# Processing the neighbour-max phase of the edge path in groups of up to four blocks

A Trainium2 kernel in raw Bass, reviewed for correctness before it was run.

## The reference

~~~python
import numpy as np
import jax
import jax.numpy as jnp
def _softmax(x, axis=-1):
    return jax.nn.softmax(x, axis=axis)
def _gelu(x):
    return jax.nn.gelu(x, approximate=True)
def _silu(x):
    return jax.nn.silu(x)
def _sigmoid(x):
    return jax.nn.sigmoid(x)
def _layernorm(x, axis=-1, eps=1e-05):
    m = jnp.mean(x, axis=axis, keepdims=True)
    v = jnp.var(x, axis=axis, keepdims=True)
    return (x - m) / jnp.sqrt(v + eps)
def _scatter_add(tgt, idx, src, axis=0):
    return tgt.at[idx].add(src)
def _segment_sum(src, seg, n):
    return jax.ops.segment_sum(src, seg, n)
kernel_name = 'mk_adj_preln_d2_adj_r2_5b7474'
def setup_inputs(seed: int=0):
    np.random.seed(seed)
    _w = jnp.asarray
    def _rec_inputs():
        import jax
        import jax.numpy as jnp
        _gk = jax.random.key(seed)
        x = -0.000929 + 1 * jax.random.normal(jax.random.fold_in(_gk, 1), (4096, 128), jnp.float32)
        _w = (1.0 + jnp.arange(4096, dtype=jnp.float32)) ** (-0.5)
        _w = _w / _w.mean()
        _pij = jnp.clip(0.000976562 * _w[:, None] * _w[None, :], 0.0, 1.0)
        _a = jax.random.uniform(jax.random.fold_in(_gk, 2), (4096, 4096)) < _pij
        adj = _a.astype(jnp.int32)
        return (x, adj)
    x, adj = _rec_inputs()
    def _L0_gnn_setup():
        import jax, jax.numpy as jnp
        import numpy as np
        NEG_INF = -9000000000000000.0
        ALPHA = 0.2
        key = jax.random.key(seed)
        k1, k2, k3, k4 = jax.random.split(key, 4)
        N, F_IN, H, D = (4096, 128, 4, 32)
        h = jax.random.normal(k1, (N, F_IN), dtype=jnp.float32)
        adj = jax.random.randint(k2, (N, N), 0, 2, dtype=jnp.int32)
        W = jax.random.normal(k3, (F_IN, H * D), dtype=jnp.float32) * (1.0 / np.sqrt(F_IN))
        a = jax.random.normal(k4, (1, H, 2 * D), dtype=jnp.float32)
        return {'h': h, 'adj': adj, 'W': W, 'a': a}
    _L0_gnn_all = _L0_gnn_setup()
    _L0_gnn_in = {k: v for k, v in _L0_gnn_all.items() if k in ('W', 'a')}
    del _L0_gnn_all
    def _L1_gnn_setup():
        import jax, jax.numpy as jnp
        import numpy as np
        from jax import lax
        N = 4096
        D = 128
        CHUNK = 128
        key = jax.random.key(seed)
        k1, k2 = jax.random.split(key)
        x = jax.random.normal(k1, (N, D), dtype=jnp.float32)
        adj = jax.random.randint(k2, (N, N), 0, 2, dtype=jnp.int32)
        return {'x': x, 'adj': adj}
    _L1_gnn_all = _L1_gnn_setup()
    _L1_gnn_in = {k: v for k, v in _L1_gnn_all.items() if k in ()}
    del _L1_gnn_all
    return {'x': x, 'adj': adj, 'L0_gnn_W': _L0_gnn_in['W'], 'L0_gnn_a': _L0_gnn_in['a']}
def reference(x, adj, L0_gnn_W, L0_gnn_a):
    import jax
    import jax.numpy as jnp
    def _L0_gnn_ref(h, adj, W, a):
        import jax, jax.numpy as jnp
        import numpy as np
        NEG_INF = -9000000000000000.0
        ALPHA = 0.2
        N = h.shape[0]
        H = a.shape[1]
        D = a.shape[2] // 2
        Wh = (h @ W).reshape(N, H, D)
        a_src = a[0, :, :D]
        a_dst = a[0, :, D:]
        s_src = jnp.einsum('nhd,hd->nh', Wh, a_src)
        s_dst = jnp.einsum('nhd,hd->nh', Wh, a_dst)
        e = s_src[:, None, :] + s_dst[None, :, :]
        e = jnp.where(e >= 0, e, ALPHA * e)
        e = jnp.where(adj[:, :, None] > 0, e, NEG_INF)
        attention = jax.nn.softmax(e, axis=1)
        h_prime = jnp.einsum('ijh,jhd->ihd', attention, Wh)
        return jax.nn.elu(h_prime.reshape(N, H * D))
    def _L1_gnn_ref(x, adj):
        import jax, jax.numpy as jnp
        import numpy as np
        from jax import lax
        N = 4096
        D = 128
        CHUNK = 128
        n, d = x.shape
        neg = jnp.finfo(x.dtype).min
        adj_chunks = adj.reshape(n // CHUNK, CHUNK, n)
        def step(carry, a):
            mask = a != 0
            masked = jnp.where(mask[:, :, None], x[None, :, :], neg)
            m = jnp.max(masked, axis=1)
            has_nbr = jnp.any(mask, axis=1)
            out = jnp.where(has_nbr[:, None], m, jnp.zeros((), x.dtype))
            return (carry, out)
        _, out = lax.scan(step, None, adj_chunks)
        return out.reshape(n, d)
    h = jnp.maximum(_layernorm(x, axis=-1), 0.0)
    x = x + _L0_gnn_ref(h, adj, L0_gnn_W, L0_gnn_a)
    h = jnp.maximum(_layernorm(x, axis=-1), 0.0)
    x = x + _L1_gnn_ref(h, adj)
    return x
_drawn_inputs = setup_inputs
def setup_inputs(seed=0):
    import zlib
    import numpy as np
    out = dict(_drawn_inputs(seed))
    spreads = {}
    factors = {}
    for name, (base, spread) in spreads.items():
        noise = np.random.default_rng([zlib.crc32(name.encode()), seed]).standard_normal(out[name].shape)
        drawn = base * np.exp(spread * noise) if base else spread * noise
        out[name] = jnp.asarray(drawn.astype(out[name].dtype))
    for name, factor in factors.items():
        out[name] = (out[name] * factor).astype(out[name].dtype)
    return out
~~~

## The kernel before

This version passed the check below.

Parts that the change does not touch are left out, as marked.

~~~python
import itertools
from contextlib import ExitStack
import concourse.bass as bass
from concourse import mybir
F32 = mybir.dt.float32
I32 = mybir.dt.int32
I16 = mybir.dt.int16
BF16 = mybir.dt.bfloat16
F16 = mybir.dt.float16
ALU = mybir.AluOpType
ACT = mybir.ActivationFunctionType
AX = mybir.AxisListType.X
P = 128
ALPHA = 0.2
NEG_INF = -9000000000000000.0
EPS = 1e-05
class Chain:
    def __init__(self, eng, sem, base=0):
        self.eng, self.sem, self.base, self.n = eng, sem, base, 0
    def step(self, ins):
        self.n += 1
        ins.then_inc(self.sem, 1)
        self.eng.wait_ge(self.sem, self.base + self.n)
def general_path(nc, x, adj, W, a, out):
    N, D = x.shape
    H = a.shape[1]
    HD = a.shape[2] // 2
    T = N // P
    TG = 4
    NGRP = T // TG
    WX = D + 2 * H
    x_v = x.rearrange("(t p) d -> p t d", p=P)
    out_v = out.rearrange("(t p) d -> p t d", p=P)
    with ExitStack() as top:
        def sb(name, shape, dt=F32):
            return top.enter_context(nc.sbuf_tensor(name, shape, dt))
        ps = top.enter_context(nc.psum_tensor("ps", [P, 8, 512], F32))
# ... lines 38 to 58 left out
        def layernorm(tag, load_x):
            with ExitStack() as ctx:
                def sem(name):
                    return ctx.enter_context(nc.semaphore(f"{tag}_{name}"))
# ... lines 63 to 69 left out
                def _(sp):
                    if load_x:
                        sp.dma_start(wx[:, 0:D], W).then_inc(w_in, 16)
                        sp.dma_start(abc[:, :], a.rearrange("o h k -> o (h k)").broadcast_to([P, 2 * D])).then_inc(w_in, 16)
                        sp.dma_start(xs[:, :, :], x_v).then_inc(x_in, 16)
                @block.gpsimd
                def _(pool):
                    if load_x:
                        nc.gpsimd.memset(ident[:, :], 0.0).then_inc(id0, 1)
                        pool.wait_ge(id0, 1)
                        nc.gpsimd.affine_select(out=ident[:, :], in_=ident[:, :], compare_op=ALU.not_equal, fill=1.0,
                                                base=0, pattern=[[-1, P]], channel_multiplier=1).then_inc(id1, 1)
                G = 8
                NC_ = T // G
# ... lines 84 to 114 left out
                def _(act):
# ... lines 116 to 122 left out
                    for g in range(NGRP):
                        act.wait_ge(tr_done, g + 1)
                        nc.scalar.copy(hT[:, g * 512:(g + 1) * 512], ps[:, g % 2, :]).then_inc(hT_ready, 1)
                        if load_x:
                            act.wait_ge(mm_done, g + 1)
                            nc.scalar.copy(whx[:, g * TG:g * TG + TG, :].rearrange("p (b k) w -> p b (k w)", b=2),
                                           ps[:, 2 + 2 * (g % 2):4 + 2 * (g % 2), 0:2 * WX]).then_inc(whx_ready, 1)
                    if load_x:
                        for h in range(H):
                            for c in range(N // 512):
                                act.wait_ge(mm_done, NGRP + h * (N // 512) + c + 1)
                                nc.scalar.copy(tb[:, h, c * 512:(c + 1) * 512], ps[:, 6 + c % 2, :]).then_inc(whx_ready, 1)
                @block.tensor
                def _(pe):
# ... lines 137 to 139 left out
                    for g in range(NGRP):
# ... lines 141 to 143 left out
                        for k in range(TG):
                            last = nc.tensor.transpose(ps[:, g % 2, k * P:(k + 1) * P], hn[:, g * TG + k, :], ident[:, :])
                        last.then_inc(tr_done, 1)
                        if load_x:
                            pe.wait_ge(hT_ready, g + 1)
# ... lines 149 to 162 left out
        def dense_attention():
            with ExitStack() as ctx:
                def sem(name):
                    return ctx.enter_context(nc.semaphore(f"g0_{name}"))
# ... lines 167 to 170 left out
                C = T // 4
                STEPS = 2 + H * 6 + 4
                @block.sync
                def _(sp):
                    with sp.Fori(0, T) as t:
                        sp.wait_ge(tile_done, t + 1)
                        sp.dma_start(adjt[:, :], adj[bass.ds(t * P, P), :]).then_inc(adj_in, 16)
                @block.vector
                def _(dve):
# ... lines 180 to 207 left out
                def _(act):
                    with act.Fori(0, T) as t:
                        for h in range(H):
# ... lines 211 to 213 left out
                            for c in range(C):
                                n = h * C + c
                                act.wait_ge(pT_done, t * (H * C) + n + 1)
                                nc.scalar.copy(pT[:, n % 2, :], ps[:, n % 2, :]).then_inc(pT_ready, 1)
                        act.wait_ge(elu_in, t + 1)
                        nc.scalar.activation(u[:, D:2 * D], u[:, 0:D], ACT.Exp).then_inc(elu_out, 1)
# ... lines 220 to 243 left out
        def dense_max():
            with ExitStack() as ctx:
                def sem(name):
                    return ctx.enter_context(nc.semaphore(f"g1_{name}"))
                NB = 4
# ... lines 249 to 253 left out
                def _(sp):
                    with sp.Fori(0, N // NB) as i:
                        for b in range(NB):
                            sp.wait_ge(copied, i * NB + NB)
                            sp.dma_start(tb[:, b, :].bitcast(I32), adj[bass.ds(i * NB + b, 1), :].broadcast_to([P, N])).then_inc(mask_in[b], 16)
                    sp.wait_ge(summed, T)
                    sp.dma_start(out_v, hn[:, :, :]).then_inc(out_done, 16)
                    sp.wait_ge(out_done, 16)
                @block.vector
                def _(dve):
                    nc.vector.memset(pooled[:, 0:NB], 0.0).then_inc(copied, NB)
                    dve.wait_ge(copied, NB)
                    with dve.Fori(0, N // NB) as i:
                        for b in range(NB):
# ... lines 268 to 271 left out
                            dve.wait_ge(row_done, i * NB + b + 1)
                        nc.vector.tensor_scalar(outT[:, bass.ds(i * NB, NB)], pooled[:, 0:NB], 1.0, None, ALU.mult).then_inc(copied, NB)
                        dve.wait_ge(copied, i * NB + 2 * NB)
                    for t in range(T):
                        dve.wait_ge(tr_done, t + 1)
                        nc.vector.tensor_tensor(hn[:, t, :], ps[:, t % 4, 0:D], xs[:, t, :], ALU.add).then_inc(summed, 1)
                @block.tensor
                def _(pe):
                    pe.wait_ge(copied, N + NB)
                    for t in range(T):
                        if t >= 4:
                            pe.wait_ge(summed, t - 3)
                        nc.tensor.transpose(ps[:, t % 4, 0:P], outT[:, t * P:(t + 1) * P], ident[:, :]).then_inc(tr_done, 1)
        layernorm("ln0", True)
        dense_attention()
        layernorm("ln1", False)
        dense_max()
ROW_GROUPS = [(0, 4, False), (4, 10, True), (10, 32, True)]
# ... lines 290 to 307 left out
BITS = 8
BIG = 1e30
WORD = 2.0 ** -25
# ... lines 311 to 357 left out
def edge_path(nc, x, adj, W, a, out, top, missed):
    N, D = x.shape
    H = a.shape[1]
    HD = a.shape[2] // 2
    T = N // P
    WX = D + 2 * H
    C = N // BITS
    plan = Plan(T)
    RING = plan.ring
    NV, NB, NBT = plan.n, plan.blocks, plan.nb
    MAXB = max(g[5] for g in plan.units)
    NA = 6
    wh_table = nc.dram_tensor("wh_table", [N, WX], F32).ap()
    h1_table = nc.dram_tensor("h1_table", [N, D], F32).ap()
    def sb(name, shape, dt=F32):
        return top.enter_context(nc.sbuf_tensor(name, shape, dt))
    ps = top.enter_context(nc.psum_tensor("psf", [P, 8, 512], F32))
# ... lines 375 to 385 left out
    keep_table = nc.dram_tensor("keep_table", [NB, P], BF16).ap()
    def edge_attention():
      with ExitStack() as ctx:
        def sbl(name, shape, dt=F32):
            return ctx.enter_context(nc.sbuf_tensor(name, shape, dt))
        def sem(name):
            return ctx.enter_context(nc.semaphore(name))
        U = max(len(b) for b in plan.batches)
        XW = max(len(b) * plan.wide(k) for k, b in enumerate(plan.batches))
        SK = max(sum(u[5] for u in b) * b[0][3] for b in plan.batches)
        UK = max(len(b) * b[0][3] for b in plan.batches)
        SIZE = max(plan.size)
        Rm = sbl("Rm", [P, RING, P], BF16)
        OQ = sbl("OQ", [P, RING, P])
        G = sbl("G", [P, RING, WX])
# ... lines 401 to 416 left out
        X = sbl("X", [P, 2, XW])
# ... lines 418 to 494 left out
        NWH = sum(len(tile_rows(wh_table, t, t + 4)) for t in range(0, T, 4))
        POINTS = 4
        FLAGS = [(0, plan.block0[NBT - 2]), (plan.block0[NBT - 2], NB)]
        POOL_LN = T // 8 - 1
        NCONST = 1 + BITS + 8 + 1
        TAKE = [3, 4, 4, 4, 4, 4, 4, 4]
# ... lines 501 to 513 left out
        def _(sp):
# ... lines 515 to 522 left out
            for c in range(4):
                for ts, rows in tile_rows(x, c * T // 4, (c + 1) * T // 4):
                    sp.dma_start(xs[:, ts, :], rows).then_inc(x_in[c], 16)
                if c in (1, 2):
                    load_adj(c - 1)
# ... lines 528 to 532 left out
            for f, (lo, hi) in enumerate(FLAGS):
# ... lines 534 to 536 left out
                for c in range(lo, hi, 30):
                    d = min(c + 30, hi)
                    sp.dma_start(flags[:, c * P:d * P], line[:, c * P:d * P].broadcast_to([P, (d - c) * P])).then_inc(flags_in, 16)
                    loads += 1
            sp.wait_ge(flags_in, 16 * loads)
        @block.gpsimd
        def _(pool):
            ch = Chain(pool, pchain)
            ch.step(nc.gpsimd.memset(ident[:, :], 0.0))
# ... lines 546 to 568 left out
            nc.gpsimd.affine_select(out=tri[:, :], in_=tri[:, :], compare_op=ALU.not_equal, fill=0.5,
                                    base=0, pattern=[[1, P]], channel_multiplier=-1).then_inc(consts, 1)
            pool.wait_ge(consts, NCONST)
            for c in range(4):
                g = slice(c * T // 4, (c + 1) * T // 4)
                pool.wait_ge(var0_ready, c + 1)
                for t in range(c * T // 4, c * T // 4 + POOL_LN):
                    last = nc.gpsimd.tensor_scalar(hn[:, t, :], xs[:, t, :], agg[:, t, 0:1], 0.0, ALU.subtract, ALU.max)
                last.then_inc(c0_pool, 1)
                nc.gpsimd.tensor_tensor(rstd[:, g], veps[:, g], half[:, g], ALU.pow).then_inc(rstd0_ready, 1)
            for g in range(1, T // 4):
                pool.wait_ge(whx_ready, 4 * g + 4)
                nc.gpsimd.tensor_tensor(whsum, whx[:, 0:4, 0:D] if g == 1 else whsum, whx[:, 4 * g:4 * g + 4, 0:D], ALU.add
                                        ).then_inc(summed, 1)
                pool.wait_ge(summed, g)
            pool.wait_ge(wh_stored, 16 * NWH)
            for k in range(NBT + 3):
                tl = plan.tiles(k - 3)
                if tl:
                    pool.wait_ge(var1_ready, 2 * (k - 3))
                    g = slice(tl[0], tl[-1] + 1)
                    ch.step(nc.gpsimd.tensor_tensor(rstd[:, g], veps[:, g], half[:, g], ALU.pow))
                    nc.gpsimd.tensor_tensor(bias[:, g], bias[:, g], rstd[:, g], ALU.mult).then_inc(rstd1_ready, 1)
                if k < NBT:
                    pool.wait_ge(idx_ready, k + 1)
                    if plan.free_after[k] >= 0:
                        pool.wait_ge(agg_done, plan.tiles(plan.free_after[k])[-1] + 1)
                    for b in range(plan.size[k]):
                        n = plan.block0[k] + b
# ... lines 598 to 601 left out
        def _(act):
# ... lines 603 to 670 left out
            def sums_out(k):
                for j, t in enumerate(plan.tiles(k)):
                    act.wait_ge(agg_done, t + 1)
                    if k - 1 >= 1:
                        act.wait_ge(hp_ready, k - 1)
                    nc.scalar.copy(ag[:, j, :], ps[:, 6 + t % 2, 0:D + H]).then_inc(ag_ready, 1)
            def h1_out(f):
                tl = plan.tiles(f)
# ... lines 679 to 701 left out
            for k in range(NBT + 1):
                if k in (NBT - 2, NBT):
                    f = (k - NBT + 2) // 2
                    act.wait_ge(keep_turned, f + 1)
                    nb = FLAGS[f][1] - FLAGS[f][0]
                    nc.scalar.copy(keepT[0:nb, f, :], ps[0:nb, 0, :].bitcast(BF16)[:, f * P:(f + 1) * P]).then_inc(keep_copied, 1)
                elus(k - 3)
                diagonals(k - 2)
# ... lines 710 to 716 left out
                if k == 1:
                    act.wait_ge(wh_stored, 16 * NWH)
                    act.wait_ge(mean_done, 1)
                    nc.scalar.copy(mwh[:, 0:D], ps[:, 7, 0:D]).then_inc(mean_ready, 1)
                sums_out(k - 2)
                sum_words_to(words_done(k, 2))
# ... lines 723 to 735 left out
        def _(pe):
            def pack(t):
# ... lines 738 to 740 left out
                for k in range(BITS):
# ... lines 742 to 745 left out
                    nc.tensor.matmul(o, packw[:, k, :], bits, start=(k == 0), stop=False)
                nc.tensor.matmul(o, ones_b[:, :], cnum[:, :], start=False, stop=True).then_inc(packed, 1)
            def means():
                pe.wait_ge(summed, T // 4 - 1)
# ... lines 750 to 785 left out
            def offsets(k):
# ... lines 787 to 790 left out
                Xk = X[:, k % 2, 0:nu * plan.wide(k)].rearrange("p (u w) -> p u w", u=nu)
                nc.tensor.matmul(ps[:, 2, 512 - nu:512], tri[:, :], Xk[:, :, K + 1], start=True, stop=True).then_inc(off_done, 1)
            def max_back(k):
                if plan.whole(k):
# ... lines 795 to 804 left out
            def select(k):
                W_ = plan.wide(k)
# ... lines 807 to 852 left out
            def turn_flags(f):
                lo, hi = FLAGS[f]
                pe.wait_ge(keep_ready, f + 1)
                pe.wait_ge(words_summed, T - 1)
                nc.tensor.transpose(ps[0:hi - lo, 0, :].bitcast(BF16)[:, f * P:(f + 1) * P], keep[:, lo:hi], identb[:, :]).then_inc(keep_turned, 1)
            for k in range(NBT + 2):
                if k in (NBT - 2, NBT):
# ... lines 860 to 880 left out
        def _(dve):
            ch = Chain(dve, chain)
            step = ch.step
            V = nc.vector
# ... lines 885 to 894 left out
            def together(*stages):
                stages = list(stages)
                while stages:
                    stages = [st for st in stages if next(st, True) is None]
            def spread(ap, n, k):
                return ap.rearrange("p (b o) -> p b o", o=1).broadcast_to([P, n, k])
            dve.wait_ge(ident_ready, 1)
            for k in range(BITS):
                V.tensor_scalar(packw[:, k, :], ident[:, :], float(1 << (8 + k)), None, ALU.mult).then_inc(packw_ready, 1)
            V.tensor_copy(identb[:, :], ident[:, :]).then_inc(packw_ready, 1)
            dve.wait_ge(w_in, 32)
            ab = abc[:, :].rearrange("p (h s d) -> p h s d", h=H, s=2)
# ... lines 907 to 928 left out
            def take_words(k, j):
                for v in range(0 if k < 0 else taken(k, j - 1), taken(k, j)):
# ... lines 931 to 935 left out
                    for g in range(GR):
                        last = V.max(wd[:, at + g * 8:at + g * 8 + 8], words[:, r, g, :])
                        if g < GR - 1:
                            words_at[b] = mark(last)
                    last.then_inc(words_used, 1)
            def extract(k):
                batch = plan.batches[k]
                nu, K, GR = len(batch), batch[0][3], batch[0][4]
                wdk = wd[:, plan.word_at[plan.unit0[k]]:][:, 0:nu * 8 * GR].rearrange("p (u w) -> p u w", u=nu)
                dve.wait_ge(words_used, plan.unit0[k] + nu)
                yield
                need(words_at[k])
                steps = plan.steps(k)
                if 8 * GR > K:
                    for q in range(K // 8):
                        for u in range(nu):
# ... lines 952 to 962 left out
                    src = wsel[:, 0:nu * K].rearrange("p (u k) -> p u k", u=nu)
                else:
                    src = wdk[:, :, 0:K]
                yield from apart(V.tensor_scalar(wi[:, 0:nu * K].rearrange("p (u k) -> p u k", u=nu), src, 1.0 / WORD, None, ALU.mult))
# ... lines 967 to 972 left out
                for q in range(K // 8):
                    for u in range(nu):
                        c0, c1 = (u * K * BITS, (u + 1) * K * BITS) if not steps else ((u * K + 8 * q) * BITS, (u * K + 8 * q + 8) * BITS)
                        n = mark(V.max(Xk[:, u, 8 * q:8 * q + 8], cnd[:, c0:c1]))
                    if q < K // 8 - 1 and not steps:
                        for u in range(nu):
                            yield
# ... lines 980 to 989 left out
                if steps:
                    cg = part[:, 0:nu * GR].rearrange("p (u g) -> p u g", u=nu)
                    yield from apart(V.tensor_reduce(cg, vk.rearrange("p u (g m) -> p u g m", m=8), AX, ALU.add))
                    mark(V.tensor_scalar(Xk[:, :, K + 3], cg[:, :, 0], -1.0, 8.0, ALU.mult, ALU.add))
                    V.tensor_reduce(Xk[:, :, K + 1], cg, AX, ALU.add).then_inc(x_ready, 1)
                else:
                    V.tensor_reduce(Xk[:, :, K + 1], vk, AX, ALU.add).then_inc(x_ready, 1)
            def rows_of_edges(k):
# ... lines 998 to 1013 left out
                for h in range(3):
                    s_k = s3[:, h, t0:t0 + 1, :].broadcast_to([P, nu, H]) if batch[0][2] > 1 else s3[:, h, t0:t0 + nu, :]
                    mark(V.tensor_copy(Xh[h][:, :, own:wide] if h < 2 else s3b[:, 0:nu, :], s_k))
                need(n)
                dve.wait_ge(off_done, k + 1)
# ... lines 1019 to 1027 left out
                V.tensor_tensor(Xh[1][:, :, 0:own], Xk[:, :, 0:own], Xh[0][:, :, 0:own], ALU.subtract).then_inc(xb_ready, 1)
                for us in ([range(nu)] if nu < 3 else [range(0, nu // 2), range(nu // 2, nu)]):
                    B0 = plan.off[k][us[0]]
                    B1 = plan.off[k][us[-1]] + batch[us[-1]][5]
# ... lines 1032 to 1035 left out
            def edges(k):
# ... lines 1037 to 1042 left out
                sel = ps[:, 2, 0:S * wide].rearrange("p (b w) -> p b w", b=S)
                n = mark(V.tensor_copy(meta[:, bl, :], sel[:, :, K:K + 3]))
                mark(V.tensor_copy(sq[:, at, :], sel[:, :, wide - H:wide]))
                yield
                need(n)
                for B, run in itertools.groupby(range(nu), lambda u: batch[u][5]):
                    run = list(run)
                    nr, b0 = len(run), plan.block0[k] + plan.off[k][run[0]]
                    ub = slice(b0, b0 + nr * B)
                    n = mark(V.tensor_tensor(kq[:, ub].rearrange("p (u b) -> p u b", u=nr),
                                             qpos[:, 0:B].rearrange("p (o b) -> p o b", o=1).broadcast_to([P, nr, B]),
                                             meta[:, ub, 0].rearrange("p (u b) -> p u b", u=nr), ALU.subtract))
                yield
                need(n)
# ... lines 1057 to 1065 left out
                yield from apart(V.tensor_tensor(eqk, slots[:, 0:K].rearrange("p (o k) -> p o k", o=1).broadcast_to([P, S, K]),
                                     spread(slot, S, K), ALU.is_equal))
                V.tensor_tensor(pr, eqk, sel[:, :, 0:K], ALU.mult).then_inc(sel_read, 1)
                yield
# ... lines 1070 to 1078 left out
                need(m)
                V.scalar_tensor_tensor(out=idx[:, bl], in0=jq[:, 1, 0:S].bitcast(I32), scalar=float((127 + 9) * C),
                                       in1=jq[:, 2, 0:S], op0=ALU.max, op1=ALU.add).then_inc(idx_ready, 1)
            def scores(k):
                K, S = plan.batches[k][0][3], plan.size[k]
# ... lines 1084 to 1091 left out
            def maxima(k):
# ... lines 1093 to 1103 left out
                yield from apart(V.tensor_tensor(emk, ps[:, 4, 0:nu * K * H].rearrange("p (k h) -> p k h", h=H), spread(vk, nu * K, H), ALU.add))
                o = mv[:, 4 * k:4 * k + nu, :] if k < 2 else mrow[:, 0:nu, :]
                yield from apart(V.tensor_reduce(o, emk.rearrange("p (u k) h -> p u h k", u=nu), AX, ALU.max))
                if k == 0:
# ... lines 1108 to 1116 left out
            def less_max(k):
                dve.wait_ge(mback_done, k)
                n0 = 0
                for j in plan.whole(k):
                    S = plan.size[j]
                    at = slice(plan.at[j], plan.at[j] + S)
                    mb_ = ps[:, 4, n0 * 12:(n0 + S) * 12].rearrange("p (b a h) -> p b h a", b=S, a=3)
                    yield from apart(V.tensor_reduce(dq[:, at, :], mb_, AX, ALU.add))
                    yield from apart(V.tensor_tensor(dq[:, at, :], e[:, at, :], dq[:, at, :], ALU.subtract))
                    V.tensor_scalar(dq[:, at, :], dq[:, at, :], 0.0, None, ALU.min).then_inc(d_ready, 1)
                    n0 += S
            def weigh(k):
                for j in plan.whole(k):
                    dve.wait_ge(p_ready, j + 1)
                    for u, unit in enumerate(plan.batches[j]):
                        at = plan.at[j] + plan.off[j][u]
                        bl = slice(at, at + unit[5])
                        g = G[:, bl, 0:D].rearrange("p b (h d) -> p b h d", h=H)
                        last = V.tensor_tensor(g, g, G[:, bl, D:D + H].rearrange("p b (h o) -> p b h o", o=1).broadcast_to(
                            [P, unit[5], H, HD]), ALU.mult)
                        if k > 1 or (j == 1 and u == len(plan.batches[1]) - 1):
                            last.then_inc(g_ready, 1)
                        yield
            def finish(k):
# ... lines 1141 to 1149 left out
                dve.wait_ge(hp_ready, k)
                yield from apart(V.scalar_tensor_tensor(out=xs[:, g, :].rearrange("p t d -> p (t d)"), in0=hp[:, 0:nt, :].rearrange("p t d -> p (t d)"), scalar=0.0,
                                                        in1=xs[:, g, :].rearrange("p t d -> p (t d)"), op0=ALU.max, op1=ALU.add))
            def finish_rest(k):
                tl = plan.tiles(k)
                nt = len(tl)
                g = slice(tl[0], tl[-1] + 1)
                dve.wait_ge(ex_ready, k)
                line = lambda ap: ap.rearrange("p t d -> p (t d)")
                yield from apart(V.scalar_tensor_tensor(out=line(xs[:, g, :]), in0=line(ex[:, 0:nt, :]), scalar=1.0,
                                                        in1=line(xs[:, g, :]), op0=ALU.min, op1=ALU.add))
                for t in tl:
                    n = mark(V.bn_stats(stats[:, t % 8, :], xs[:, t, :]))
                yield
                need(n)
# ... lines 1165 to 1185 left out
            def when(there, stage, k):
                return [stage(k)] if there else []
            take_words(-1, POINTS - 1)
            for k in range(NBT + 3):
# ... lines 1190 to 1199 left out
                together(*when(0 <= k - 2 < NBT, maxima, k - 2))
                take_words(k, 0)
                if k == 0:
                    split_scores()
                together(*when(new, rows_of_edges, k), *when(plan.whole(k - 2), less_max, k - 2))
                together(*when(plan.tiles(k - 3), finish_rest, k - 3))
                take_words(k, 1)
                if k == 2:
                    split_mean()
                together(*when(plan.whole(k - 2), weigh, k - 2))
                together(*when(new, edges, k))
                if k in (NBT - 3, NBT - 1):
                    lo, hi = FLAGS[0 if k == NBT - 3 else 1]
                    V.tensor_scalar(keep[:, lo:hi], kq[:, lo:hi], 0.0, None, ALU.is_gt).then_inc(keep_ready, 1)
                take_words(k, 2)
                together(*when(0 <= k - 1 < NBT, scores, k - 1))
                take_words(k, 3)
            tl = plan.tiles(NBT - 1)
            last_h1 = E2[:, 0:len(tl) * D].rearrange("p (t d) -> p t d", d=D)
            dve.wait_ge(rowe_done, NBT)
            for j, t in enumerate(tl):
                V.tensor_scalar(last_h1[:, j, :], xs[:, t, :], agg[:, t, 0:1], 0.0, ALU.subtract, ALU.max).then_inc(above_mean, 1)
            dve.wait_ge(above_mean, len(tl))
            dve.wait_ge(rstd1_ready, NBT - 1)
            for j, t in enumerate(tl[len(tl) // 2:], len(tl) // 2):
                V.tensor_scalar(last_h1[:, j, :], last_h1[:, j, :], rstd[:, t:t + 1], None, ALU.mult).then_inc(last_h1_ready, 1)
            dve.wait_ge(words_summed, T)
            n = mark(V.tensor_scalar(none[:, :], sums[:, :], 2.0 ** 24 * WORD, None, ALU.is_ge))
            m = mark(V.tensor_scalar(sums[:, :], sums[:, :], 1.0 / (C * WORD), -(C - 1) / 2.0, ALU.mult, ALU.add))
            mark(V.tensor_reduce(totals[:, 1:2], high[:, :], AX, ALU.add))
            need(n)
            mark(V.tensor_reduce(totals[:, 2:3], none[:, :], AX, ALU.add))
            need(m)
            n = mark(V.tensor_reduce(totals[:, 0:1], sums[:, :], AX, ALU.add))
            need(n)
            step(V.tensor_scalar(totals[:, 1:2], totals[:, 1:2], 1.0 / C, None, ALU.mult))
            step(V.tensor_copy(missed[:, 0:3], totals[:, 0:3]))
            step(V.tensor_scalar(last_q[:, :], meta[:, :, 1], -1.0, None, ALU.add))
            step(V.tensor_tensor(last_q[:, :], last_q[:, :], kq[:, :], ALU.is_equal))
    def edge_max():
      with ExitStack() as ctx:
        def sbl(name, shape, dt=F32):
            return ctx.enter_context(nc.sbuf_tensor(name, shape, dt))
        def sem(name):
            return ctx.enter_context(nc.semaphore(name))
        NG = 24
        BACK = (3, 4, 7)
        rows_out = sbl("rows_out", [P, T, D])
        G1 = sbl("G1", [P, NG, P])
        onesf = sbl("onesf", [P, P])
        S = sbl("S", [P, 5, P])
        Sb = sbl("Sb", [P, 4, P])
        OL = sbl("OL", [P, 6, P])
        pl = sbl("pl", [P, 1, P])
        found = [sem(f"g1_in{b}") for b in range(NG)]
        ones_ready, tr_done = sem("ones_ready"), sem("tr_done")
        scan_done, back_done, sb_ready, ol_ready, pool_done, pool_used, out_ready, stored, miss_done, mchain = (
            sem("scan_done"), sem("back_done"), sem("sb_ready"), sem("ol_ready"), sem("pool_done"), sem("pool_used"),
            sem("out_ready"), sem("stored"), sem("miss_done"), sem("mchain"))
        block = ctx.enter_context(nc.Block("edges1"))
        LASTB = {plan.unit_block0[i] + plan.units[i][5] - 1: i for i in range(NV)}
        FIRSTB = {plan.unit_block0[i]: i for i in range(NV)}
        @block.gpsimd
        def _(pool):
            for n in range(NB):
                if n >= NG:
                    pool.wait_ge(tr_done, n - NG + 1)
                pool.indirect_dma_start(G1[:, n % NG, :], None, h1_table,
                                        bass.IndirectOffsetOnAxis(ap=idx[:, n:n + 1], axis=0)).then_inc(found[n % NG], 16)
        @block.scalar
        def _(act):
            for n in range(NB + 4):
                if 0 <= n - 4 < NB:
                    m = n - 4
                    act.wait_ge(back_done, m + 1)
                    if m >= 4:
                        act.wait_ge(pool_done, m - 3)
                    nc.scalar.copy(Sb[:, m % 4, :], ps[:, BACK[m % 3], 0:P]).then_inc(sb_ready, 1)
        @block.tensor
        def _(pe):
            pe.wait_ge(ones_ready, 1)
            nc.tensor.matmul(ps[:, 6, 0:3], onesf[:, :], missed[:, 0:3], start=True, stop=True).then_inc(miss_done, 1)
            for n in range(NB + 5):
                if 0 <= n - 1 < NB:
                    m = n - 1
                    pe.wait_ge(found[m % NG], 16 * (m // NG + 1))
                    if m >= 3:
                        pe.wait_ge(scan_done, m - 2)
                    nc.tensor.transpose(ps[:, m % 3, 0:P], G1[:, m % NG, :], ident[:, :]).then_inc(tr_done, 1)
                if 0 <= n - 3 < NB:
                    m = n - 3
                    pe.wait_ge(scan_done, m + 1)
                    if m >= 3:
                        pe.wait_ge(sb_ready, m - 2)
                    nc.tensor.transpose(ps[:, BACK[m % 3], 0:P], S[:, m % 5, :], ident[:, :]).then_inc(back_done, 1)
                if 0 <= n - 5 < NB:
                    m = n - 5
                    i = max(v for v in range(NV) if plan.unit_block0[v] <= m)
                    pe.wait_ge(sb_ready, m + 1)
                    pe.wait_ge(ol_ready, m + 1)
                    if m in FIRSTB and i >= 2:
                        pe.wait_ge(pool_used, i - 1)
                    nc.tensor.matmul(ps[:, 5 + i % 2, 0:P], OL[:, m % 6, :], Sb[:, m % 4, :],
                                     start=(m in FIRSTB), stop=(m in LASTB)).then_inc(pool_done, 1)
        @block.vector
        def _(dve):
            V = nc.vector
            ch = Chain(dve, mchain)
            V.memset(onesf[:, :], 1.0).then_inc(ones_ready, 1)
            dve.wait_ge(miss_done, 1)
            ch.step(V.tensor_copy(missed[:, 0:3], ps[:, 6, 0:3]))
            ch.step(V.tensor_tensor(missed[:, 1:2], missed[:, 0:1], missed[:, 1:2], ALU.subtract))
            ch.step(V.scalar_tensor_tensor(out=missed[:, 2:3], in0=missed[:, 0:1], scalar=2.0 ** 24, in1=missed[:, 2:3], op0=ALU.is_ge, op1=ALU.add))
            ch.step(V.tensor_tensor(missed[:, 2:3], missed[:, 1:2], missed[:, 2:3], ALU.add))
            ch.step(V.tensor_copy(missed[:, 3:4].bitcast(I32), missed[:, 2:3]))
            for n in range(NB + 7):
                if n < NB:
                    dve.wait_ge(tr_done, n + 1)
                    if n >= 5:
                        dve.wait_ge(back_done, n - 4)
                    if n:
                        dve.wait_ge(scan_done, n)
                    start = 0.0 if n in FIRSTB else S[:, (n - 1) % 5, P - 1:P]
                    V.tensor_tensor_scan(S[:, n % 5, :], flags[:, n * P:(n + 1) * P], ps[:, n % 3, 0:P], start, ALU.mult, ALU.max
                                         ).then_inc(scan_done, 1)
                    if n >= 6:
                        dve.wait_ge(pool_done, n - 5)
                    V.tensor_scalar(OL[:, n % 6, :], iota[:, 0:P], meta[:, n, 2:3], last_q[:, n:n + 1], ALU.is_equal, ALU.mult
                                    ).then_inc(ol_ready, 1)
                m = n - 6
                if m in LASTB:
                    i = LASTB[m]
                    t, r, F, K, GR, B = plan.units[i]
                    dve.wait_ge(pool_done, m + 1)
                    o = ps[:, 5 + i % 2, 0:P]
                    if F > 1:
                        if r == 0:
                            last = V.tensor_copy(pl[:, 0, :], o)
                        else:
                            last = V.tensor_tensor(pl[:, 0, :], pl[:, 0, :], o, ALU.max)
                        last.then_inc(pool_used, 1)
                        dve.wait_ge(pool_used, i + 1)
                        if r == F - 1:
                            V.scalar_tensor_tensor(out=rows_out[:, t, :], in0=pl[:, 0, :], scalar=-1.0, in1=xs[:, t, :],
                                                   op0=ALU.add, op1=ALU.add).then_inc(out_ready, 1)
                    else:
                        V.scalar_tensor_tensor(out=rows_out[:, t, :], in0=o, scalar=-1.0, in1=xs[:, t, :],
                                               op0=ALU.add, op1=ALU.add).then_inc(pool_used, 1)
        @block.sync
        def _(sp):
            for t in range(T):
                sp.wait_ge(pool_used, plan.last[t] + 1)
                if t == 0:
                    sp.wait_ge(out_ready, 1)
                (_, rows), = tile_rows(out, t, t + 1)
                sp.dma_start(rows[:, 0, :], rows_out[:, t, :]).then_inc(stored, 16)
            sp.wait_ge(stored, 16 * T)
    edge_attention()
    edge_max()
def gnn_kernel(nc, x, adj, W, a, out):
    with ExitStack() as kept:
        missed = kept.enter_context(nc.sbuf_tensor("missed", [P, 4], F32))
        with ExitStack() as top:
            edge_path(nc, x, adj, W, a, out, top, missed)
        gap = nc.values_load(missed[0:1, 3:4].bitcast(I32), min_val=0, max_val=1 << 24)
        with nc.If(gap > 0):
            general_path(nc, x, adj, W, a, out)
_INS = ['x', 'adj', 'L0_gnn_W', 'L0_gnn_a']
_OUTS = [((4096, 128), 'float32')]
def kernel(**inputs):
    import numpy as _np
    import concourse.bacc as _bacc
    from concourse import mybir as _mybir
    from concourse.bass_utils import run_bass_kernel_spmd as _run
    nc = _bacc.Bacc("TRN2", target_bir_lowering=False, num_devices=1)
    arrays, args = {}, []
    for name in _INS:
        a = _np.ascontiguousarray(inputs[name])
        arrays[f"in_{name}_dram"] = a
        args.append(nc.dram_tensor(f"in_{name}_dram", a.shape, _mybir.dt.from_np(a.dtype), kind="ExternalInput").ap())
    for i, (shape, dtype) in enumerate(_OUTS):
        dt = _mybir.dt.from_np(_np.dtype(dtype))
        args.append(nc.dram_tensor(f"out_{i}_dram", shape, dt, kind="ExternalOutput").ap())
    gnn_kernel(nc, *args)
    r = _run(nc, [arrays], core_ids=[0])
    got = tuple(r.results[0][f"out_{i}_dram"] for i in range(len(_OUTS)))
    return got[0]
~~~

## The change

The second layer's max aggregation used to handle one 128-slot block at a time, paying fixed instruction and semaphore cost per block on every engine. The new version gathers, transposes, scans, transposes back and copies in groups of four blocks, so a group fills one PSUM bank and needs one scan and one PSUM copy. Group sizes taper to two and one at the end to shorten the drain. Rings become three groups deep, or six for the gather, and `pool_done` now counts ends of groups and units instead of blocks.

~~~diff
--- before.py
+++ after.py
@@ -1241,16 +1241,22 @@
         def sbl(name, shape, dt=F32):
             return ctx.enter_context(nc.sbuf_tensor(name, shape, dt))
         def sem(name):
             return ctx.enter_context(nc.semaphore(name))
-        NG = 24
+        Q = 4
+        NG = 6
         BACK = (3, 4, 7)
+        SIZES = [Q] * ((NB - 6) // Q) + [Q // 2] * ((NB - 2 - (NB - 6) // Q * Q) // 2)
+        SIZES += [1] * (NB - sum(SIZES))
+        GROUPS = [(sum(SIZES[:g]), w) for g, w in enumerate(SIZES)]
+        assert sum(SIZES) == NB and max(SIZES) == Q
+        GROUP_OF = [g for g, w in enumerate(SIZES) for _ in range(w)]
         rows_out = sbl("rows_out", [P, T, D])
-        G1 = sbl("G1", [P, NG, P])
+        G1 = sbl("G1", [P, NG, Q, P])
         onesf = sbl("onesf", [P, P])
-        S = sbl("S", [P, 5, P])
-        Sb = sbl("Sb", [P, 4, P])
-        OL = sbl("OL", [P, 6, P])
+        S = sbl("S", [P, 3, Q * P])
+        Sb = sbl("Sb", [P, 3, Q * P])
+        OL = sbl("OL", [P, 3, Q, P])
         pl = sbl("pl", [P, 1, P])
         found = [sem(f"g1_in{b}") for b in range(NG)]
         ones_ready, tr_done = sem("ones_ready"), sem("tr_done")
         scan_done, back_done, sb_ready, ol_ready, pool_done, pool_used, out_ready, stored, miss_done, mchain = (
@@ -1258,50 +1264,60 @@
             sem("out_ready"), sem("stored"), sem("miss_done"), sem("mchain"))
         block = ctx.enter_context(nc.Block("edges1"))
         LASTB = {plan.unit_block0[i] + plan.units[i][5] - 1: i for i in range(NV)}
         FIRSTB = {plan.unit_block0[i]: i for i in range(NV)}
+        ENDS = sorted(set(LASTB) | {n0 + w - 1 for n0, w in GROUPS})
+        ends_to = lambda m: ENDS.index(m) + 1
+        UNIT_OF = [max(v for v in range(NV) if plan.unit_block0[v] <= m) for m in range(NB)]
         @block.gpsimd
         def _(pool):
-            for n in range(NB):
-                if n >= NG:
-                    pool.wait_ge(tr_done, n - NG + 1)
-                pool.indirect_dma_start(G1[:, n % NG, :], None, h1_table,
-                                        bass.IndirectOffsetOnAxis(ap=idx[:, n:n + 1], axis=0)).then_inc(found[n % NG], 16)
+            for g, (n0, w) in enumerate(GROUPS):
+                if g >= NG:
+                    pool.wait_ge(tr_done, g - NG + 1)
+                for q in range(w):
+                    pool.indirect_dma_start(G1[:, g % NG, q, :], None, h1_table,
+                                            bass.IndirectOffsetOnAxis(ap=idx[:, n0 + q:n0 + q + 1], axis=0)).then_inc(found[g % NG], 16)
         @block.scalar
         def _(act):
-            for n in range(NB + 4):
-                if 0 <= n - 4 < NB:
-                    m = n - 4
-                    act.wait_ge(back_done, m + 1)
-                    if m >= 4:
-                        act.wait_ge(pool_done, m - 3)
-                    nc.scalar.copy(Sb[:, m % 4, :], ps[:, BACK[m % 3], 0:P]).then_inc(sb_ready, 1)
+            for g, (n0, w) in enumerate(GROUPS):
+                act.wait_ge(back_done, g + 1)
+                if g >= 3:
+                    act.wait_ge(pool_done, ends_to(sum(GROUPS[g - 3]) - 1))
+                nc.scalar.copy(Sb[:, g % 3, 0:w * P], ps[:, BACK[g % 3], 0:w * P]).then_inc(sb_ready, 1)
         @block.tensor
         def _(pe):
             pe.wait_ge(ones_ready, 1)
             nc.tensor.matmul(ps[:, 6, 0:3], onesf[:, :], missed[:, 0:3], start=True, stop=True).then_inc(miss_done, 1)
-            for n in range(NB + 5):
-                if 0 <= n - 1 < NB:
-                    m = n - 1
-                    pe.wait_ge(found[m % NG], 16 * (m // NG + 1))
-                    if m >= 3:
-                        pe.wait_ge(scan_done, m - 2)
-                    nc.tensor.transpose(ps[:, m % 3, 0:P], G1[:, m % NG, :], ident[:, :]).then_inc(tr_done, 1)
-                if 0 <= n - 3 < NB:
-                    m = n - 3
-                    pe.wait_ge(scan_done, m + 1)
-                    if m >= 3:
-                        pe.wait_ge(sb_ready, m - 2)
-                    nc.tensor.transpose(ps[:, BACK[m % 3], 0:P], S[:, m % 5, :], ident[:, :]).then_inc(back_done, 1)
-                if 0 <= n - 5 < NB:
-                    m = n - 5
-                    i = max(v for v in range(NV) if plan.unit_block0[v] <= m)
-                    pe.wait_ge(sb_ready, m + 1)
-                    pe.wait_ge(ol_ready, m + 1)
-                    if m in FIRSTB and i >= 2:
-                        pe.wait_ge(pool_used, i - 1)
-                    nc.tensor.matmul(ps[:, 5 + i % 2, 0:P], OL[:, m % 6, :], Sb[:, m % 4, :],
-                                     start=(m in FIRSTB), stop=(m in LASTB)).then_inc(pool_done, 1)
+            for step in range(len(GROUPS) + 2):
+                if step < len(GROUPS):
+                    g, (n0, w) = step, GROUPS[step]
+                    pe.wait_ge(found[g % NG], 16 * sum(SIZES[g % NG:g + 1:NG]))
+                    if g >= 3:
+                        pe.wait_ge(scan_done, g - 2)
+                    for q in range(w):
+                        last = nc.tensor.transpose(ps[:, g % 3, q * P:(q + 1) * P], G1[:, g % NG, q, :], ident[:, :])
+                    last.then_inc(tr_done, 1)
+                if 0 <= step - 1 < len(GROUPS):
+                    g, (n0, w) = step - 1, GROUPS[step - 1]
+                    pe.wait_ge(scan_done, g + 1)
+                    if g >= 3:
+                        pe.wait_ge(sb_ready, g - 2)
+                    for q in range(w):
+                        last = nc.tensor.transpose(ps[:, BACK[g % 3], q * P:(q + 1) * P], S[:, g % 3, q * P:(q + 1) * P], ident[:, :])
+                    last.then_inc(back_done, 1)
+                if 0 <= step - 2 < len(GROUPS):
+                    g, (n0, w) = step - 2, GROUPS[step - 2]
+                    pe.wait_ge(sb_ready, g + 1)
+                    pe.wait_ge(ol_ready, g + 1)
+                    for q in range(w):
+                        m = n0 + q
+                        i = UNIT_OF[m]
+                        if m in FIRSTB and i >= 2:
+                            pe.wait_ge(pool_used, i - 1)
+                        last = nc.tensor.matmul(ps[:, 5 + i % 2, 0:P], OL[:, g % 3, q, :], Sb[:, g % 3, q * P:(q + 1) * P],
+                                                start=(m in FIRSTB), stop=(m in LASTB))
+                        if m in ENDS:
+                            last.then_inc(pool_done, 1)
         @block.vector
         def _(dve):
             V = nc.vector
             ch = Chain(dve, mchain)
@@ -1311,41 +1327,48 @@
             ch.step(V.tensor_tensor(missed[:, 1:2], missed[:, 0:1], missed[:, 1:2], ALU.subtract))
             ch.step(V.scalar_tensor_tensor(out=missed[:, 2:3], in0=missed[:, 0:1], scalar=2.0 ** 24, in1=missed[:, 2:3], op0=ALU.is_ge, op1=ALU.add))
             ch.step(V.tensor_tensor(missed[:, 2:3], missed[:, 1:2], missed[:, 2:3], ALU.add))
             ch.step(V.tensor_copy(missed[:, 3:4].bitcast(I32), missed[:, 2:3]))
-            for n in range(NB + 7):
-                if n < NB:
-                    dve.wait_ge(tr_done, n + 1)
-                    if n >= 5:
-                        dve.wait_ge(back_done, n - 4)
-                    if n:
-                        dve.wait_ge(scan_done, n)
-                    start = 0.0 if n in FIRSTB else S[:, (n - 1) % 5, P - 1:P]
-                    V.tensor_tensor_scan(S[:, n % 5, :], flags[:, n * P:(n + 1) * P], ps[:, n % 3, 0:P], start, ALU.mult, ALU.max
+            def row_maxima(m):
+                i = LASTB[m]
+                t, r, F, K, GR, B = plan.units[i]
+                dve.wait_ge(pool_done, ends_to(m))
+                o = ps[:, 5 + i % 2, 0:P]
+                if F > 1:
+                    if r == 0:
+                        last = V.tensor_copy(pl[:, 0, :], o)
+                    else:
+                        last = V.tensor_tensor(pl[:, 0, :], pl[:, 0, :], o, ALU.max)
+                    last.then_inc(pool_used, 1)
+                    dve.wait_ge(pool_used, i + 1)
+                    if r == F - 1:
+                        V.scalar_tensor_tensor(out=rows_out[:, t, :], in0=pl[:, 0, :], scalar=-1.0, in1=xs[:, t, :],
+                                               op0=ALU.add, op1=ALU.add).then_inc(out_ready, 1)
+                else:
+                    V.scalar_tensor_tensor(out=rows_out[:, t, :], in0=o, scalar=-1.0, in1=xs[:, t, :],
+                                           op0=ALU.add, op1=ALU.add).then_inc(pool_used, 1)
+            for step in range(len(GROUPS) + 2):
+                if step < len(GROUPS):
+                    g, (n0, w) = step, GROUPS[step]
+                    dve.wait_ge(tr_done, g + 1)
+                    if g >= 3:
+                        dve.wait_ge(back_done, g - 2)
+                    if g:
+                        dve.wait_ge(scan_done, g)
+                    start = S[:, (g - 1) % 3, SIZES[g - 1] * P - 1:SIZES[g - 1] * P] if g else 0.0
+                    V.tensor_tensor_scan(S[:, g % 3, 0:w * P], flags[:, n0 * P:(n0 + w) * P], ps[:, g % 3, 0:w * P], start, ALU.mult, ALU.max
                                          ).then_inc(scan_done, 1)
-                    if n >= 6:
-                        dve.wait_ge(pool_done, n - 5)
-                    V.tensor_scalar(OL[:, n % 6, :], iota[:, 0:P], meta[:, n, 2:3], last_q[:, n:n + 1], ALU.is_equal, ALU.mult
-                                    ).then_inc(ol_ready, 1)
-                m = n - 6
-                if m in LASTB:
-                    i = LASTB[m]
-                    t, r, F, K, GR, B = plan.units[i]
-                    dve.wait_ge(pool_done, m + 1)
-                    o = ps[:, 5 + i % 2, 0:P]
-                    if F > 1:
-                        if r == 0:
-                            last = V.tensor_copy(pl[:, 0, :], o)
-                        else:
-                            last = V.tensor_tensor(pl[:, 0, :], pl[:, 0, :], o, ALU.max)
-                        last.then_inc(pool_used, 1)
-                        dve.wait_ge(pool_used, i + 1)
-                        if r == F - 1:
-                            V.scalar_tensor_tensor(out=rows_out[:, t, :], in0=pl[:, 0, :], scalar=-1.0, in1=xs[:, t, :],
-                                                   op0=ALU.add, op1=ALU.add).then_inc(out_ready, 1)
-                    else:
-                        V.scalar_tensor_tensor(out=rows_out[:, t, :], in0=o, scalar=-1.0, in1=xs[:, t, :],
-                                               op0=ALU.add, op1=ALU.add).then_inc(pool_used, 1)
+                    if g >= 3:
+                        dve.wait_ge(pool_done, ends_to(sum(GROUPS[g - 3]) - 1))
+                    for q in range(w):
+                        last = V.tensor_scalar(OL[:, g % 3, q, :], iota[:, 0:P], meta[:, n0 + q, 2:3], last_q[:, n0 + q:n0 + q + 1],
+                                               ALU.is_equal, ALU.mult)
+                    last.then_inc(ol_ready, 1)
+                if step >= 2:
+                    n0, w = GROUPS[step - 2]
+                    for m in range(n0, n0 + w):
+                        if m in LASTB:
+                            row_maxima(m)
         @block.sync
         def _(sp):
             for t in range(T):
                 sp.wait_ge(pool_used, plan.last[t] + 1)
~~~

## The check

The check is the build for the chip, then a run in the instruction-level simulator with its race detector on. The run must end, and the outputs must be finite and agree with the reference within bounds. The ways it can end:

A. it passes
B. a data race: two accesses to the same memory (SBUF, PSUM or DRAM) that nothing orders, a PSUM bank conflict among them
C. a semaphore race: a wait that different increments can meet, or an increment or clear that is not ordered with a wait and can change what the wait sees
D. deadlock or hang: instructions wait on each other for ever, whether the build finds the cycle, the simulator stops, or the run times out
E. NaN or inf turns up in an output or on the way
F. wrong values: finite, but they differ from the reference by more than the check allows
G. a read of memory that was never written or still holds another tile's data, or an access out of bounds
H. the build refuses the kernel: no space, an operand or instruction that the hardware rules do not allow, or a check of the builder such as low-precision accumulation
I. the chip stops the program with an error

## The review, before the run

**Group table.** `(NB - 6) // Q` groups of four leave 6 to 9 blocks. Twos cover 4, 4, 6 or 6 of those, and two or three ones finish. The sum is NB, as the assert checks.

**Gather ring.** `G1` has six slots of up to four blocks, the same 12 KiB as before.
- The pool engine reuses slot `g % NG` after `tr_done >= g - NG + 1`, so group g-6 has been transposed.
- PE waits for `16 * sum(SIZES[g % NG:g + 1:NG])`. This is the exact total of all DMAs on that semaphore so far.
- The DMAs of group g+6 cannot start before that wait has been met, so no partial count can satisfy it.

**Forward banks 0–2.** A full group is 512 fp32, exactly one 2 KiB bank. PE rewrites bank `g % 3` after `scan_done >= g - 2`, which means the scan of g-3 has finished. `layernorm` already packs four transposes into one bank and signals on the last.

**Scan ring `S`.**
- The write of slot `g % 3` waits for `back_done >= g - 2`, so group g-3 has been turned back.
- The carry reads the last column of slot `(g - 1) % 3`, using the previous group's own width, after `scan_done >= g`.

**Scan across unit boundaries: the place that deserves the least trust.** The old code forced `start = 0.0` at every `FIRSTB`; the new one does so only at group 0.
- Correctness now depends on the flag of a unit's first slot being 0. `keep` is `kq > 0`, and `kq` is `qpos[:, 0:B]` minus the row start in `meta[..., 0]`.
- The equality of `meta[..., 1] - 1` with `kq` shows that `kq` counts from 0 inside a row. Rows inside a unit already relied on that zero flag in the passing version.
- The first nonempty row of a unit starts at offset 0, so its first flag is 0. A slot without an owner has count 0, so `last_q` is 0 there and nothing leaves it.
- The carry is finite and the data are not negative. `max(0 * state, data)` therefore equals the old result.

**Back banks 3, 4, 7 and `Sb`.** PE waits for `sb_ready >= g - 2` before rewriting a bank. ACT waits for `pool_done` at the end of group g-3 before rewriting `Sb`. Both name the previous user of the slot.

**`OL`.** The write waits for the same group end. Only the last `tensor_scalar` increments `ol_ready`; in-order completion covers the others. The passing code uses this idiom, for example `last.then_inc(c0_pool, 1)`.

**`pool_done`.** PE increments it once for each m in `ENDS`, in ascending m. Every waited m is a `LASTB` or a group end, so `ends_to` gives the exact count.

**Banks 5 and 6.** Unit i waits for `pool_used >= i - 1`, so unit i-2 has been read. Adjacent units use different banks. The DVE read of `ps[:, 6, 0:3]` precedes scan 0, and PE passes `scan_done` before any pooling matmul.

**Deadlock.** Suppose units i, i+1 and i+2 share a group, so that PE stalls mid-group at step s.
- PE has already issued the transposes of group s and the back transposes of s-1.
- DVE step s needs `tr_done` s+1, `back_done` s-2 and the pool end of group s-3, all available. It then reaches `row_maxima` for group s-2.
- The first unit's end has its own increment in `ENDS`, so DVE consumes it and PE resumes.
- The two extra steps on PE and DVE drain the last group.

**Output.** `pl`, `rows_out`, `out_ready` and the store waits on `pool_used` keep their old per-unit order.

**Space.** `S`, `Sb` and `OL` grow from 7.5 to 18 KiB per partition. The attention buffers are released before this phase, and 18 semaphores are freed. The complete allocation is not shown, which leaves a small risk.

**Shapes and names.** The carry slice is [P, 1]. Short groups read only the columns they wrote. The loop variable `step` does not clash with `ch.step`.

Chances: A 88, B 3, C 1, D 2, E 1, F 2, G 1, H 2, I 0.

Forecast: A

## The result

The version passed the check. It also gave the right result on a Trainium2 chip.

## Which parts matter

Each of these was run through the same check:

- the change without its part at lines 1282 to 1303 (from `for n in range(NB + 5):`) of the kernel before: was refused by the build ("AssertionError: matmul output partition dimension mismatch: expected 512 (lhsT free dimension), but got 128 /   line 1378, in gnn_kernel: edge_path(nc, x, adj, W, a, out, top, missed) /   line 1373, in edge_path: edge_max()")
- the change without its part at lines 1315 to 1347 (from `for n in range(NB + 7):`) of the kernel before: was refused by the build ("AssertionError: tensor_tensor_scan free size mismatch: AP[0] has 512 elements per partition, AP[1] has 128 elements per partition /   line 1379, in gnn_kernel: edge_path(nc, x, adj, W, a, out, top, missed) /   line 1374, in edge_path: edge_max()")

## Why

The version passed the build, the simulator with its race detector, and a run on a chip. The ordering below is read from the code. The slips named here were not run.

**Gather.** Up to four DMAs of a group share one semaphore. PE waits for `16 * sum(SIZES[g % NG:g + 1:NG])`, the total of every DMA issued on that slot up to and including group g. The pool engine refills the slot only after `tr_done` reaches `g - NG + 1`, and PE raises that after meeting the wait. No later DMA can therefore help to satisfy an earlier count. A wait for `16 * (g // NG + 1)` could pass with most of the group still in flight. A fixed `16 * Q` per trip would ask for more than the short tail groups ever deliver.

**Four transposes in one bank.** The targets are disjoint column ranges of one 2 KiB bank, and nothing accumulates there. The Trainium skill's page "PSUM — Partial Sum Buffer" says that such packing is safe for that reason. `scan_done >= g - 2` keeps PE off a bank until the scan of group g-3 has read it.

**Scan carry.** The next scan starts from `S[:, (g - 1) % 3, SIZES[g - 1] * P - 1:SIZES[g - 1] * P]` after `dve.wait_ge(scan_done, g)`. That wait matters even on one engine. The Trainium skill's page "VectorE: DVE Perf Modes" reports stale reads of a `[P,1]` operand without a semaphore. Using `Q * P - 1` instead would read an old column after a short group.

**Units that begin inside a group.** The old `start = 0.0` at each `FIRSTB` cannot be applied there. The zero now comes from the flag of the unit's first slot, `keep = kq > 0`. With that flag at 0, `ALU.mult` then `ALU.max` gives `max(0, data)`, and the data are relu outputs. The copy into `meta` is printed, but some of the lines that compute the row starts it copies are left out, so the zero flag is inferred. The matching outputs support it for the inputs tried.

**Ring reuse.** `S` waits for `back_done >= g - 2`. `Sb` and `OL` both wait for `ends_to(sum(GROUPS[g - 3]) - 1)`, the last matmul of group g-3. Each wait names the slot's previous user.

**`pool_done`.** It now rises only `if m in ENDS`, in ascending m, and every waited m is a group end or a unit end. Where some blocks are neither, leaving the unit-end waiter on the old `m + 1` would ask for a count that no longer exists at the end, and that waiter would hang.

**A possible cycle.** In one group's matmul loop, PE may stop at `pe.wait_ge(pool_used, i - 1)`. Before that point in its own order it has issued the transposes of its current step and the back transposes of the group before. DVE's matching step needs only those and older counts, and then calls `row_maxima` for the same group. Unit ends inside a group have their own increment, so DVE proceeds and PE is released. Counting only group ends could have deadlocked when three units share a group.

**Runs with a part left out.** Keeping the old PE loop was refused with "expected 512 (lhsT free dimension), but got 128". Keeping the old DVE loop was refused with "AP[0] has 512 elements per partition, AP[1] has 128 elements per partition". They show that both engine loops must change with the group-wide buffers. Both stopped at shapes, so they say nothing about whether any single wait is needed.

**Not settled.** How many units share a group in this plan is not shown. Inputs that take `general_path` instead were not shown to run, and no timing is given.

## On a chip

The version also gave the right result on a Trainium2 chip, so little is left open for these inputs. A single reported result does not show how stable it is over repeated runs, nor what other graphs do; nothing shown covers either. The PSUM skill page says that colliding engines raise an error and are not made to wait, so the bank ordering rests entirely on the waits in the code.

## The review in hindsight

The forecast was right. The deciding step was the scan-boundary paragraph. It saw that `start = 0.0` at every `FIRSTB` had become a start only at group 0, and asked what else cuts the carry. It found the flag that rows inside a unit already relied on. The walk through PE stopping mid-group also closed the hang, by noting that the first unit's end "has its own increment in `ENDS`".

One citation is weak. For `OL` the review says in-order completion covers the earlier `tensor_scalar` instructions and quotes `last.then_inc(c0_pool, 1)`. That line follows `nc.gpsimd.tensor_scalar`, so it is a Pool precedent, while the new code runs on the Vector engine. The condition `if k > 1 or (j == 1 and u == len(plan.batches[1]) - 1)` in `weigh` would have been closer, since there one Vector increment can stand for earlier ones. The conclusion held all the same.

## What to carry to other kernels

When per-block work is gathered into groups, recount every semaphore in the new unit and check that each waiter and each increment use the same list, short tail groups included. Where a group can span a boundary that used to reset state, find what now does the reset inside the data. Where one engine can stop in the middle of a group, check that every increment of its own that its release depends on comes before the point where it stops. A part left out that the build refuses on a shape shows only that the parts belong together.
